# A change to a kernel

A Trainium2 kernel in raw Bass. Each change is traced through the code before it is run; then its result is given, and at the end why.

## The inputs

From the reference program:

~~~python
kernel_name = 'mk_xattn_ffn_d1_seqx_r2_d8ec2c'
~~~

The reference program's inputs, by name, type and shape:

~~~text
x: float32 [8, 100, 512]
ctx_1024: float32 [8, 722, 512]
L0_xattn_in_proj_w: float32 [1536, 512]
L0_xattn_in_proj_b: float32 [1536]
L0_xattn_out_proj_w: float32 [512, 512]
L0_xattn_out_proj_b: float32 [512]
L0_xattn_wq: float32 [512, 512]
L0_xattn_bq: float32 [512]
L0_xattn_wk: float32 [512, 512]
L0_xattn_bk: float32 [512]
L0_xattn_wv: float32 [512, 512]
L0_xattn_bv: float32 [512]
L0_xattn_w1: float32 [2048, 512]
L0_xattn_b1: float32 [2048]
L0_xattn_w2: float32 [512, 2048]
L0_xattn_b2: float32 [512]
L0_xattn_g1: float32 [512]
L0_xattn_be1: float32 [512]
L0_xattn_g2: float32 [512]
L0_xattn_be2: float32 [512]
L0_xattn_g3: float32 [512]
L0_xattn_be3: float32 [512]
L0_ffn_Wg: float32 [512, 8]
L0_ffn_w1: float32 [512, 2048]
L0_ffn_w2: float32 [2048, 512]
~~~

## The kernel

This version passes the check below. Parts that the changes do not touch are left out, as marked.

~~~python
from contextlib import ExitStack
import concourse.bass as bass
from concourse import mybir
F32 = mybir.dt.float32
F32R = mybir.dt.float32r
ALU = mybir.AluOpType
ACT = mybir.ActivationFunctionType
AX = mybir.AxisListType
P = 128
B, T, D = 8, 100, 512
M = 722
FF = 2048
NE = 8
N = B * T
HALF = N // 2
HB = B // 2
KC = D // P
MC = (M + P - 1) // P
MH = M // 2
MW = MH + 1
ML = M - (MC - 1) * P
# ... lines 22 to 26 left out
SCALE = 1.0 / float(D) ** 0.5
WARM_UP = 11
U_Q, U_K, U_VO, S_CQ, S_CK, U_A, U_CV = range(7)
U_F = 7
# ... lines 31 to 37 stand in the diff
         + [(U_A, 0), (U_A, 1), (U_CV, 0), (U_CV, 1)])
for _first in (U_F, U_M):
    _up, _down = [[_first + 2 * j + i for j in range(NF)] for i in range(2)]
# ... lines 41 to 50 left out
POS = {nh: i for i, nh in enumerate(ORDER)}
LAST = {n: max(POS[n, 0], POS[n, 1]) for n in range(NU) if (n, 0) in POS}
SLOT = [{U_Q: 0, U_K: 1, U_VO: 3, S_CQ: 0, S_CK: 1, U_A: 0, U_CV: 1, U_F: 0, U_F + 1: 1}.get(
# ... lines 54 to 57 left out
assert len(SPLIT_AT) == len(LOADED) - 3
STRASSEN = (U_F + 2, U_F + 4, U_M + 2, U_M + 4, U_M + 6)
PARTED = U_M + 2
PRODUCTS = 14
MOVED = {U_F + 3: POS[U_F + 2, 0], U_F + 5: POS[U_F + 3, 1], U_M + 5: POS[U_M + 3, 1], U_M + 7: POS[U_M + 5, 1]}
assert all(POS[_n, 1] == POS[_n, 0] + 1 for _n in STRASSEN if _n != PARTED)
SPLIT_AT = {at: n for at, n in SPLIT_AT.items() if n not in STRASSEN and n not in MOVED}
assert not any(at in SPLIT_AT for at in MOVED.values())
SPLIT_AT.update({at: n for n, at in MOVED.items()})
BLOCKS_AT = {(U_F, 1): (U_F + 2, [[], [], [], [0, 1, 2, 3, 4]]), (U_F + 1, 1): (U_F + 2, [[5, 6], [], [], []]),
             (U_F + 3, 0): (U_F + 4, [[0, 1], [2, 3], [4], [5]]), (U_F + 3, 1): (U_F + 4, [[6], [], [], []]),
             (U_M, 0): (U_M + 2, [[], [0, 1], [], [2]]), (U_M, 1): (U_M + 2, [[], [3, 4], [5], [6]]),
             (U_M + 3, 0): (U_M + 4, [[0, 1], [2], [], [3]]), (U_M + 3, 1): (U_M + 4, [[4, 5, 6], [], [], []]),
             (U_M + 5, 0): (U_M + 6, [[0, 1], [2, 3], [4, 5], [6]])}
# ... lines 72 to 78 stand in the diff
POOL_UNITS = (U_Q, S_CQ, S_CK, U_CV, U_F, U_F + 1, U_F + 2, U_M, U_M + 1)
C_BQ, C_BK, C_BV, C_BO, C_CBQ, C_CBK, C_CBV, C_B1 = 0, 4, 8, 12, 16, 20, 24, 28
C_B2, C_G1, C_E1, C_G2, C_E2, C_WG = 44, 48, 52, 56, 60, 64
C_ALL = C_WG + KC * NE
# ... lines 83 to 93 stand in the diff
        return KC
    return 2 if h == 0 else len(HANDED) - 2
def gemm_count(n, h, e):
    return sum(groups(m, p) for m, p in ORDER[:POS[n, h]]) + e + 1
def gemm_through(n):
    m, h = ORDER[LAST[n]]
    return gemm_count(m, h, groups(m, h) - 1)
def part_of(n, i):
    first = handed(n, 0)
    return (0, i) if i < first else (1, i - first)
def act_count(n, h, e):
    if n in STRASSEN:
        h, e = part_of(n, HANDED.index((h, e)))
    return sum(handed(m, p) for m, p in ORDER[:POS[n, h]] if act_writes(m)) + e + 1
# ... lines 108 to 112 left out
    return KINDS[n] in ("fp32", "relu_bias", "down_first")
def build(nc, x, ctxt, ctxn, wvo, wts, consts, g3, be3, out):
    with ExitStack() as ctx:
        def sem(name):
            return ctx.enter_context(nc.semaphore(name))
        base = 16512
        at = {}
# ... lines 120 to 124 left out
        def sb(name, region, offset, shape, dt=F32):
            return nc.alloc_sbuf_tensor_at(name, shape, dt, offset=at[region] + offset)
        HS = KC * HALF * 4
        def halves(name, region, dt=F32R, start=0, step=2 * HS):
            return [sb(name + str(h), region, start + step * h, [P, KC, HALF], dt) for h in range(2)]
        XH = halves("XH", "X")
        XL = halves("XL", "X", start=HS)
        XS = halves("XS", "X", F32)
        xn = [sb("xn%d" % h, "R3", HB * D * 4 * h, [T, HB, D]) for h in range(2)]
        qT = halves("qT", "R1", F32)
        kT = halves("kT", "R1", F32, HS)
# ... lines 136 to 138 left out
        XK = [sb("XK%d" % h, "R1", 2 * HS + HS * h, [P, KC, HALF]) for h in range(2)]
# ... lines 140 to 153 left out
        sprob = [sb("sprob%d" % h, "R5", 1600 * h, [T, HB, T]) for h in range(2)]
        sprobT = [sb("sprobT%d" % h, "R5", 3200 + 1600 * h, [T, HB, T]) for h in range(2)]
# ... lines 156 to 161 left out
        cnR = sb("cnR", "R6", KC * M * 4, [P, MC, D])
        cnR1 = sb("cnR1", "W", KC * M * 4, [P, 2, D])
        wat = [("W", 0), ("W", 16384), ("R6", 0), ("R5", 8192)]
        WH = [sb("WH%d" % i, r, o, [P, KC, D], F32R) for i, (r, o) in enumerate(wat)]
        WL = [sb("WL%d" % i, r, o + 8192, [P, KC, D], F32R) for i, (r, o) in enumerate(wat)]
        WR = sb("WR", "W", 32768, [P, KC, D])
        WRK = sb("WRK", "R6", KC * M * 4, [P, KC, D])
        XF = [sb("XF0", "R6", 16384, [P, KC, HALF]), sb("XF1", "R2", 2 * HS, [P, KC, HALF])]
        TH = sb("TH", "R4", 0, [P, 8, HALF], F32R)
        TL = [sb("TL0", "R4", 2 * HS, [P, 6, HALF], F32R), sb("TL1", "R2", 3 * HS, [P, 2, HALF], F32R)]
        TS = [sb("TS0", "R4", 2 * HS, [P, 6, HALF]), sb("TS1", "R2", 3 * HS, [P, 2, HALF])]
        WXH = [sb("WXH0", "R5", 8192, [P, 3, 2, D // 2], F32R), sb("WXH1", "R2", 2 * HS, [P, 3, 2, D // 2], F32R)]
        WXL = [sb("WXL0", "R5", 14336, [P, 3, 2, D // 2], F32R), sb("WXL1", "R6", 16384, [P, 3, 2, D // 2], F32R)]
# ... lines 175 to 180 stand in the diff
        off = [0]
        def small(name, shape, dt=F32):
# ... lines 183 to 189 left out
        cst = small("cst", [P, C_ALL])
        u_o = sb("u_o", "R2", 16384, [P, D])
        u_q = sb("u_q", "R2", 25600, [P, D])
        u_k = sb("u_k", "R2", 27648, [P, D])
# ... lines 194 to 196 left out
        ones1 = small("ones1", [P, 1])
        wgS = small("wgS", [P, KC, 2 * NE], F32R)
        vob = small("vob", [P, KC])
# ... lines 200 to 211 left out
        gl, gtop, gexp = [sb(name, "R5", o, [T, B, NE]) for name, o in (("gl", 7296), ("gtop", 7552), ("gexp", 7808))]
        gsm = small("gsm", [T, 8, B])
        assert off[0] <= 2976, off[0]
        ps = ctx.enter_context(nc.psum_tensor("ps", [P, 8, 512], F32))
# ... lines 216 to 220 left out
        wk_loaded = sem("wk_loaded")
# ... lines 222 to 235 left out
        w_high = sem("w_high")
        w_low = sem("w_low")
# ... lines 238 to 244 stand in the diff
        vo_made = sem("vo_made")
        vo_high, vo_low = sem("vo_high"), sem("vo_low")
        vo_bias, vob_ready = sem("vo_bias"), sem("vob_ready")
# ... lines 248 to 251 left out
        gemm_done = sem("gemm_done")
        act_evac, dve_evac = sem("act_evac"), sem("dve_evac")
# ... lines 254 to 260 left out
        x_high, x_ready = sem("x_high"), sem("x_ready")
        s_scores, s_max, s_exp, s_norm = sem("s_scores"), sem("s_max"), sem("s_exp"), sem("s_norm")
# ... lines 263 to 267 left out
        u_o_ready, u_q_ready, u_k_ready = sem("u_o_ready"), sem("u_q_ready"), sem("u_k_ready")
# ... lines 269 to 287 left out
        def half(t, h, k):
            return t[h][:, k, :]
# ... lines 290 to 304 left out
        def wait_cn_loaded(eng, b, i):
# ... lines 306 to 309 left out
            else:
                eng.wait_ge(cn_loaded[i], (16 if i < 2 else 48) * (b + 1))
        def wait_w_low(eng, n, k):
            if n == U_VO:
                eng.wait_ge(vo_low, k + 1)
                return
            if n == U_A:
                eng.wait_ge(qk_low, k + 1)
                return
            here = n in POOL_UNITS
            before = KC * sum((m in POOL_UNITS) == here for m in WHOLE[:WHOLE.index(n)])
            if n == U_Q and k >= KC // 2:
                eng.wait_ge(w0_low, k - KC // 2 + 1)
                return
            if n == U_M and k == KC - 1:
                eng.wait_ge(um_low, 1)
# ... lines 326 to 335 stand in the diff
            if b >= 1 and i == 2:
                eng.wait_ge(cn_low_pool, b)
            else:
                eng.wait_ge(cn_low, i + 1 if b == 0 else 3 + 2 * (b - 1) + i + 1)
        def bank(n, h, e):
            return e % 2 if (n, h) == (U_CV, 0) else e
        def raw(ap):
            return ap.bitcast(F32)
        def blocks(n, i):
# ... lines 345 to 347 left out
            ks, es = [(0, 0), (2, 0), (2, D // 2), (0, D // 2)][i]
            return [w[SLOT[n]][:, ks:ks + 2, es:es + D // 2] for w in (WH, WL, WS)]
        def raw_block(ks, es):
            return WR[:, 2 * ks:2 * ks + 2, es * D // 2:(es + 1) * D // 2]
# ... lines 352 to 357 stand in the diff
            return gemm_count(n, 0, i) if i < first else gemm_count(n, 1, i - first)
        def product_banks(n):
            return [0, 2, 4, 6, 0, 2, 4] if n == PARTED else [4, 0, 2, 6, 0, 4, 6]
        def wait_block_low(eng, n, i):
            if n == PARTED and i < 3:
                eng.wait_ge(block_low_pool, i + 1)
                return
            at = STRASSEN.index(n)
            on_pool = 3 if at >= STRASSEN.index(PARTED) else 0
            eng.wait_ge(block_low, 7 * at + i + 1 - on_pool)
        operand = {}
        for n in range(NU):
            operand[n] = (XH, XL)
# ... lines 371 to 391 left out
        def _(sp):
# ... lines 393 to 413 left out
            def load_weights(n):
# ... lines 415 to 418 left out
                elif LOADED[i - 1] in STRASSEN:
                    at = STRASSEN.index(LOADED[i - 1])
                    sp.wait_ge(block_sum, 4 * (at + 1))
                    wait_block_low(sp, LOADED[i - 1], 2)
                else:
                    if LOADED[i - 1] == U_M:
                        wait_w_low(sp, U_M, KC - 2)
                    wait_w_low(sp, LOADED[i - 1], KC - 1)
                if n == S_CK:
                    sp.wait_ge(u_q_ready, 1)
                elif n == U_CV:
                    sp.wait_ge(u_k_ready, 1)
                sp.dma_start(WR[:, :, :], wts[i]).then_inc(weights_loaded, 16)
            def load_ct(b):
                for i in range(2):
                    if b == 3:
                        sp.wait_ge(gemm_done, gemm_through(U_A))
                    elif b >= 1:
                        sp.wait_ge(ct_low, 2 * ct_prior(b) + i + 1)
                    sp.dma_start(raw_ct(b, i),
                                 ctxt[b, 2 * P * i:2 * P * (i + 1), :].rearrange("(k p) m -> p k m", p=P)
# ... lines 440 to 447 stand in the diff
                    elif i == 0 and b >= 3:
                        wait_cn_low(sp, b - 2, i)
# ... lines 450 to 457 left out
                    if i == 2:
                        rows = (MC - 1) * P
                        sp.dma_start(cnR[0:MLA, MC - 1, :], ctxn[b, rows:rows + MLA, :]).then_inc(cn_loaded[i], 16)
                        sp.dma_start(cnR[MLA:ML, MC - 1, :], ctxn[b, rows + MLA:M, :]).then_inc(cn_loaded[i], 16)
# ... lines 462 to 507 left out
        def _(pool):
# ... lines 509 to 520 left out
            def split_weights(n, chunks=range(KC)):
                for k in chunks:
                    pool.wait_ge(w_high, KC * WHOLE.index(n) + k + 1)
                    pool.tensor_tensor(WL[SLOT[n]][:, k, :], WR[:, k, :], raw(WH[SLOT[n]][:, k, :]),
                                       ALU.subtract).then_inc(w_low_pool, 1)
# ... lines 526 to 537 left out
            def sum_blocks(n):
# ... lines 539 to 549 left out
                a11, a12, a21, a22 = raw_block(0, 0), raw_block(1, 0), raw_block(0, 1), raw_block(1, 1)
                s2, s3, s1, s4 = [blocks(n, i)[2] for i in range(3, 7)]
# ... lines 552 to 557 left out
            def sum_features(f):
                if f == 0:
                    pool.wait_ge(x_ready, 24)
# ... lines 561 to 564 left out
                t2, t3, t4, t1 = [sums(t)[2] for t in range(4)]
                pool.tensor_tensor(t1, b12, b11, ALU.subtract).then_inc(feature_sum, 1)
                pool.wait_ge(feature_sum, 4 * f + 1)
                pool.tensor_tensor(t2, b22, t1, ALU.subtract).then_inc(feature_sum, 1)
                pool.wait_ge(feature_sum, 4 * f + 2)
                pool.tensor_tensor(t4, t2, b21, ALU.subtract).then_inc(feature_sum, 1)
                pool.tensor_tensor(t3, b22, b12, ALU.subtract).then_inc(feature_sum, 1)
            split_o(1)
            inverse_deviation(0, 0)
# ... lines 574 to 585 stand in the diff
            split_weights(S_CK)
            inverse_deviation(2, 0)
            inverse_deviation(3, 1)
            pool.wait_ge(to_feat, 16)
            for t in (ctH[1], ctL[1]):
                pool.memset(t[:, :, M:724].bitcast(F32), 0.0).then_inc(pads_set, 1)
            for t in prob:
                pool.memset(t[:, M:MC * P], 0.0).then_inc(pads_set, 1)
            split_weights(U_CV)
            for b in range(1, B):
                split_cn(b, 2)
            split_weights(U_F)
# ... lines 598 to 624 left out
        def _(pe):
            def unit(n, h, groups=range(KC), chunks=range(KC)):
                at = POS[n, h]
                mh, ml = operand[n]
                for e in groups:
                    pn, ph = ORDER[at - 1]
# ... lines 631 to 634 left out
                    elif (n, h) == (U_CV, 1):
                        if e < 2:
                            pe.wait_ge(dve_evac, dve_count(U_CV, 0, e + 2))
                        elif e == 2:
# ... lines 639 to 644 stand in the diff
                            pe.wait_ge(first_copied, 2 * at_parted + e + 1)
                        else:
                            pe.wait_ge(before_relu, 8 * at_parted + e - 1)
                    elif pn == PARTED:
                        pe.wait_ge(before_relu, 8 * STRASSEN.index(PARTED) + e + 3)
                    elif pn in STRASSEN:
                        if e < 2:
                            pe.wait_ge(before_relu, 8 * STRASSEN.index(pn) + e + 3)
                        else:
                            pe.wait_ge(two_summed, 2 * STRASSEN.index(pn) + e - 1)
                    elif at >= 1:
                        if frees_on_act(pn):
                            pe.wait_ge(act_evac, act_count(pn, ph, e))
                        else:
                            pe.wait_ge(dve_evac, dve_count(pn, ph, e))
                    dst = ps[:, bank(n, h, e), 0:HALF]
# ... lines 661 to 676 left out
            def strassen(n, products=range(7)):
# ... lines 678 to 681 left out
                def b(h, k):
                    return XH[h][:, k:k + 2, :], XL[h][:, k:k + 2, :]
                moving = [b(0, 0), b(0, 2), sums(0), sums(1), sums(2), sums(3), b(1, 2)]
                for i in products:
# ... lines 686 to 688 left out
                    for e in range(2):
# ... lines 690 to 698 left out
                        if n == PARTED:
# ... lines 700 to 707 left out
                            else:
                                pe.wait_ge(two_summed, 2 * at + e + 1)
                        elif i in (0, 3) and at >= 1:
                            pe.wait_ge(before_relu, 8 * at)
# ... lines 712 to 715 left out
                        elif i == 4:
                            pe.wait_ge(before_relu, 8 * at + e + 1)
                        elif i == 5:
                            pe.wait_ge(first_copied, 2 * at + e + 1)
                        elif i == 6:
                            pe.wait_ge(three_summed, 2 * at + e + 1)
                        cols = slice(e * P, (e + 1) * P)
                        for k in range(2):
                            pe.matmul(dst, ah[:, k, cols], bh[:, k, :], start=(k == 0), stop=False)
# ... lines 725 to 730 stand in the diff
                mh, ml = operand[n]
                for c in range(2):
                    cols = slice(c * HALF // 2, (c + 1) * HALF // 2)
                    dst = ps[:, e if c == 0 else 0, cols]
                    pe.wait_ge(dve_evac, dve_count(pn, ph, e) if c == 0 else dve_count(n, h, 0))
                    for k in range(KC):
                        wh = WH[SLOT[n]][:, k, e * P:(e + 1) * P]
                        wl = WL[SLOT[n]][:, k, e * P:(e + 1) * P]
                        pe.matmul(dst, wh, mh[h][:, k, cols], start=(k == 0), stop=False)
                        pe.matmul(dst, wh, ml[h][:, k, cols], start=False, stop=False)
                        mm = pe.matmul(dst, wl, mh[h][:, k, cols], start=False, stop=(k == KC - 1))
                    mm.then_inc(gemm_done, 1)
            def to_features(i, h, tiles):
# ... lines 744 to 746 left out
                first = 0 if i == 0 and h == 0 else 4
                for k in range(KC):
                    for j in range(HB):
                        mm = pe.transpose(ps[:, first + k, j * T:(j + 1) * T], tiles[:, j, k * P:(k + 1) * P],
                                          ident[0:T, 0:T])
                    mm.then_inc(to_feat, 1)
            def to_tokens(i, h, n, src, chunks=range(KC)):
                for k in chunks:
# ... lines 755 to 757 left out
                    for j in range(HB):
# ... lines 759 to 766 left out
                        elif h == 1:
                            pe.wait_ge(x_ready, 8 * i + j + 1)
                            if i == 3:
                                pe.wait_ge(x_copied, j + 1)
                        else:
                            pe.wait_ge(x_ready, 8 * min(i, 4))
                        mm = pe.transpose(ps[0:T, 4 + j, k * P:(k + 1) * P], src[h][:, k, j * T:(j + 1) * T],
                                          ident[:, :])
# ... lines 775 to 782 stand in the diff
                        mm = pe.matmul(ps[0:T, 4 + h, cols], qT[h][:, k, cols], kT[h][:, k, cols],
                                       start=(k == 0), stop=(k == KC - 1))
                mm.then_inc(s_scores, 1)
# ... lines 786 to 789 left out
            def combine_low(k):
# ... lines 791 to 797 left out
                for e in range(KC):
                    mm = pe.matmul(ps[:, 4 + e, :], VH[:, k, e * P:(e + 1) * P], OL[:, k, :], start=False,
                                   stop=(k == KC - 1))
# ... lines 801 to 810 stand in the diff
                wait_w_low(pe, S_CK, k)
                qh, ql = WH[SLOT[S_CQ]], WL[SLOT[S_CQ]]
                kh, kl = WH[SLOT[S_CK]], WL[SLOT[S_CK]]
                if k == 0:
                    pe.wait_ge(gv_ready, 2)
                for e in groups:
                    if k == 0:
                        pe.wait_ge(dve_evac, dve_count(U_VO, 1, e))
                    dst, cols = ps[:, e, :], slice(e * P, (e + 1) * P)
                    pe.matmul(dst, qh[:, k, cols], kh[:, k, :], start=(k == 0), stop=False)
                    pe.matmul(dst, qh[:, k, cols], kl[:, k, :], start=False, stop=False)
                    mm = pe.matmul(dst, ql[:, k, cols], kh[:, k, :], start=False, stop=(k == KC - 1))
                    if k == KC - 1:
                        mm.then_inc(qk_made, 1)
            def combine_cross_bias(g, u, ready):
                pe.wait_ge(ready, 1)
                pe.wait_ge(dve_evac, dve_count(U_VO, 1, g))
                for e in range(KC):
                    mm = pe.matmul(ps[:, g, HALF + e:HALF + e + 1], u[:, e * P:(e + 1) * P], ones1[:, :],
                                   start=True, stop=True)
                mm.then_inc(gv_made, 1)
            def self_prob_transpose(h):
                pe.wait_ge(s_norm, h + 1)
                if h == 1:
                    pe.wait_ge(vob_ready, 1)
                for j in range(HB):
                    mm = pe.transpose(ps[0:T, 6 + h, j * T:(j + 1) * T], sprob[h][:, j, :], ident[0:T, 0:T])
                mm.then_inc(s_probT, 1)
            def self_attend(h):
# ... lines 840 to 846 stand in the diff
                        mm = pe.matmul(ps[:, k, j * T:(j + 1) * T], tok[:, HB * h + j, k * P:(k + 1) * P],
                                       sprobT[h][:, j, :], start=True, stop=True)
                    mm.then_inc(s_att, 1)
            def key_bias_columns():
                pe.wait_ge(x_ready, 16)
                for b in range(B):
                    if b % HB == 0:
                        pe.wait_ge(key_ready, b // HB + 1)
                    mm = pe.matmul(ps[0:T, 6, b:b + 1], keyX[b // HB][:, b % HB * T:(b % HB + 1) * T], ones1[:, :],
                                   start=True, stop=True)
                mm.then_inc(c_col, 1)
# ... lines 858 to 918 left out
            def gate_columns():
                pe.wait_ge(g_rows_sb, 2)
                for b in range(B):
                    mm = pe.transpose(ps[0:T, 6, 2 * NE * b:2 * NE * (b + 1)], glog[:, b * T:(b + 1) * T],
# ... lines 923 to 937 left out
            for _ in range(WARM_UP):
# ... lines 939 to 941 left out
                combine_low(k)
            combine_high(KC - 1)
# ... lines 944 to 958 stand in the diff
            unit(U_VO, 0, [3])
            self_attend(1)
# ... lines 961 to 963 left out
            combine_cross_bias(1, u_q, u_q_ready)
# ... lines 965 to 1021 left out
            strassen(PARTED, range(2, 7))
# ... lines 1023 to 1026 left out
            to_tokens(4, 1, NU - 1, acc, [0, 1, 2])
            last_group()
            to_tokens(4, 1, NU - 1, acc, [3])
# ... lines 1030 to 1042 stand in the diff
                    act.wait_ge(ct_low, 2 * B)
                    wait_cn_low(act, B - 2, 0)
                if k == 0 and BEFORE[n] is not None:
                    act.wait_ge(gemm_done, gemm_through(BEFORE[n]))
                elif k == 0 and SLOT[n] == 2:
# ... lines 1048 to 1054 stand in the diff
                    act.wait_ge(to_feat, 16)
                if b >= 2:
                    act.wait_ge(c_scores, b - 1)
                act.activation(ctH[b % 2][:, 2 * i:2 * i + 2, 0:M], raw_ct(b, i), ACT.Copy).then_inc(ct_high, 1)
            def split_cn(b, i):
# ... lines 1060 to 1062 left out
                act.activation(cnH[:, 2 * i:2 * i + 2, :], raw_cn(b, i), ACT.Copy).then_inc(cn_high, 1)
            def unit(n, h, groups=range(KC)):
                for e in groups:
                    src = ps[:, bank(n, h, e), 0:HALF]
                    kind = KINDS[n]
# ... lines 1068 to 1076 stand in the diff
                        col = C_B1 + KC * ((n - U_F) // 2) + e
                        act.activation(half(AT, h, e), src, ACT.Relu, bias=cst[:, col:col + 1])
                        act.activation(half(AH, h, e), src, ACT.Relu,
                                       bias=cst[:, col:col + 1]).then_inc(act_evac, 1)
                    elif kind == "relu":
                        act.activation(half(AH, h, e), src, ACT.Relu).then_inc(act_evac, 1)
                    elif kind == "down_first":
                        act.activation(half(acc, h, e), src, ACT.Copy).then_inc(act_evac, 1)
                    if POS[n, h] in SPLIT_AT:
                        for k in [[0, 1], [2], [3], []][e]:
                            split_weights(SPLIT_AT[POS[n, h]], k)
                    if (n, h) in SUMS_AT:
                        f, here = SUMS_AT[n, h]
                        for t in here[e]:
                            act.wait_ge(feature_sum, 4 * f + (3 if t == 0 else 4))
                            hi, _, whole = sums(t)
                            act.activation(hi, whole, ACT.Copy).then_inc(feature_high, 1)
                    if (n, h) in BLOCKS_AT:
                        m, here = BLOCKS_AT[n, h]
                        for i in here[e]:
                            split_block(m, i)
            def split_block(n, i):
                at = STRASSEN.index(n)
# ... lines 1100 to 1162 left out
            def self_exp(h):
                act.wait_ge(s_max, h + 1)
                for j in range(HB):
                    b = HB * h + j
                    ex = act.activation(sprob[h][:, j, :], ps[0:T, 4 + h, j * T:(j + 1) * T], ACT.Exp,
                                        bias=snb[:, b:b + 1], scale=SCALE, accum_out=ssum[:, b:b + 1])
                ex.then_inc(s_exp, 1)
            def self_normalise(h):
                act.wait_ge(s_rec, h + 1)
                for j in range(HB):
                    b = HB * h + j
                    nm = act.activation(sprob[h][:, j, :], sprob[h][:, j, :], ACT.Copy, scale=srec[:, b:b + 1])
                nm.then_inc(s_norm, 1)
# ... lines 1176 to 1209 left out
            def split_vo(k):
                act.wait_ge(v_loaded[k], 16)
                act.activation(VH[:, k, :], VR[:, k, :], ACT.Copy).then_inc(v_high, 1)
                act.wait_ge(o_loaded[k], 16)
                act.activation(OH[:, k, :], OR[:, k, :], ACT.Copy).then_inc(o_high, 1)
# ... lines 1215 to 1217 left out
            split_weights(U_Q, 0)
            split_weights(U_Q, 1)
            norm_features(0, 0)
            split_weights(U_Q, 2)
            split_weights(U_Q, 3)
            for e in range(KC):
                act.wait_ge(vo_made, e + 1)
                act.activation(WH[SLOT[U_VO]][:, e, :], ps[:, 4 + e, :], ACT.Copy).then_inc(vo_high, 1)
# ... lines 1226 to 1250 stand in the diff
            self_attended(1)
            normalise(1, 0, tiles[0])
# ... lines 1253 to 1256 left out
            for e in range(KC):
# ... lines 1258 to 1260 left out
                act.activation(WH[SLOT[U_A]][:, e, :], ps[:, e, :], ACT.Copy).then_inc(qk_high, 1)
# ... lines 1262 to 1346 left out
        def _(dve):
            steps = [0]
            def settle(ins):
                steps[0] += 1
                ins.then_inc(dve_step, 1)
# ... lines 1352 to 1359 stand in the diff
                dve.tensor_tensor(ctL[b % 2][:, 2 * i:2 * i + 2, 0:M], raw_ct(b, i),
                                  raw(ctH[b % 2][:, 2 * i:2 * i + 2, 0:M]), ALU.subtract).then_inc(ct_low, 1)
            def split_cn(b, i):
                dve.wait_ge(cn_high, 3 * b + i + 1)
                dve.tensor_tensor(cnL[:, 2 * i:2 * i + 2, :], raw_cn(b, i),
                                  raw(cnH[:, 2 * i:2 * i + 2, :]), ALU.subtract).then_inc(cn_low, 1)
            def unit(n, h, groups=range(KC)):
                for e in groups:
                    src = ps[:, bank(n, h, e), 0:HALF]
                    kind = KINDS[n]
                    if act_writes(n) and dve_writes(n):
                        dve.wait_ge(act_evac, act_count(n, h, e))
                    elif dve_writes(n):
                        dve.wait_ge(gemm_done, gemm_count(n, h, e))
# ... lines 1374 to 1482 left out
            def bias_product(u, w, col, n, ready, chunks=range(KC)):
                for k in chunks:
                    if n is not None:
                        dve.wait_ge(w_high, KC * WHOLE.index(n) + k + 1)
                    b = cst[:, col + k:col + k + 1]
                    if k == 0:
                        ins = dve.tensor_scalar(u[:, :], w[:, 0, :], b, None, ALU.mult)
                    else:
                        ins = dve.scalar_tensor_tensor(out=u[:, :], in0=w[:, k, :], scalar=b, in1=u[:, :],
                                                       op0=ALU.mult, op1=ALU.add)
                    if k < KC - 1:
                        settle(ins)
                    else:
                        ins.then_inc(ready, 1)
# ... lines 1497 to 1553 left out
            def self_max(h):
                dve.wait_ge(s_scores, h + 1)
                settle(dve.tensor_reduce(smx[:, HB * h:HB * (h + 1)],
                                         ps[0:T, 4 + h, 0:HALF].rearrange("p (j s) -> p j s", j=HB), AX.X, ALU.max))
                dve.tensor_scalar(snb[:, HB * h:HB * (h + 1)], smx[:, HB * h:HB * (h + 1)], -SCALE, None,
                                  ALU.mult).then_inc(s_max, 1)
            def self_normalise(h):
                dve.wait_ge(s_exp, h + 1)
                dve.reciprocal(srec[:, HB * h:HB * (h + 1)], ssum[:, HB * h:HB * (h + 1)]).then_inc(s_rec, 1)
# ... lines 1563 to 1670 left out
            for k in range(KC // 2, KC):
                dve.wait_ge(w_high, k + 1)
                dve.tensor_tensor(WL[SLOT[U_Q]][:, k, :], WR[:, k, :], raw(WH[SLOT[U_Q]][:, k, :]),
                                  ALU.subtract).then_inc(w0_low, 1)
            for e in range(KC):
                dve.wait_ge(vo_high, e + 1)
# ... lines 1677 to 1704 stand in the diff
            unit(U_VO, 0, [2])
            bias_product(u_k, WR, C_CBQ, S_CK, u_k_ready, [1])
            unit(U_VO, 0, [3])
            bias_product(u_k, WR, C_CBQ, S_CK, u_k_ready, [2, 3])
# ... lines 1709 to 1861 left out
~~~

## The check

Each version is built for the chip and then run in the instruction-level simulator with its race detector on. The run must end, and the outputs must be finite and agree with the reference within bounds. A version can fail by a data race, a semaphore race, a deadlock, NaN or inf, wrong values, a read of memory that it has not written, or a refusal by the build. The simulator fills memory that was never written with NaN and refuses most reads of bytes that still belong to an earlier tile.

## Change 1, to the kernel above

~~~diff
--- before.py
+++ after.py
@@ -31,7 +31,7 @@
 U_M = U_F + 2 * NF
 NU = U_M + 2 * NF
 LOADED = [n for n in range(NU) if n not in (U_VO, U_A)]
-KINDS = (["fp32", "fp32", "residual", None, None, "split", "residual"]
+KINDS = (["fp32", "key", "residual", None, None, "split", "residual"]
          + ["relu_bias", "down_residual"] + ["relu_bias", "down_add"] * (NF - 1)
          + ["relu", "down_first"] + ["relu", "down_add"] * (NF - 1))
 ORDER = ([(U_Q, 0), (U_K, 0), (U_Q, 1), (U_K, 1), (U_VO, 0), (U_VO, 1)]
@@ -72,7 +72,7 @@
 SUMS_AT = {(U_F + 1, 1): (0, [[], [0], [1], [2, 3]]),
            (U_M + 1, 1): (1, [[0], [1], [2], [3]])}
 HANDED = [(0, 0), (0, 1), (0, 2), (0, 3), (1, 2), (1, 3), (1, 0), (1, 1)]
-WHOLE = [n for n in LOADED if n not in STRASSEN]
+WHOLE = [n for n in LOADED if n not in STRASSEN and n != U_K]
 assert all(POS[n, 0] > at for at, n in SPLIT_AT.items() if n in LAST)
 for _n in (U_K, U_CV, U_F + 1):
     SPLIT_AT = {at: n for at, n in SPLIT_AT.items() if n != _n}
@@ -83,11 +83,11 @@
 def act_writes(n):
     return KINDS[n] in ("fp32", "split", "relu_bias", "relu", "down_first")
 def dve_writes(n):
-    return KINDS[n] not in ("fp32", "down_first")
+    return KINDS[n] not in ("fp32", "key", "down_first")
 def groups(n, h):
-    if n not in STRASSEN:
+    if n not in STRASSEN and n != U_K:
         return KC
-    first = 2 if n == PARTED else 5
+    first = 2 if n in (PARTED, U_K) else 5
     return 2 * first if h == 0 else PRODUCTS - 2 * first
 def handed(n, h):
     if n != PARTED:
@@ -175,6 +175,14 @@
         WXS = [sb("WXS0", "R5", 14336, [P, 3, 2, D // 2]), sb("WXS1", "R6", 16384, [P, 3, 2, D // 2])]
         WS = [sb("WS%d" % i, r, o + 8192, [P, KC, D]) for i, (r, o) in enumerate(wat[:3])]
         mid = sb("mid", "R5", 20480, [P, 2, HALF])
+        X0 = sb("X0", "R5", 0, [P, KC, HALF])
+        KXH = sb("KXH", "R2", 0, [P, 3, 2, D // 2], F32R)
+        KXL = sb("KXL", "R2", 18432, [P, 3, 2, D // 2], F32R)
+        KXS = sb("KXS", "R2", 18432, [P, 3, 2, D // 2])
+        kmid = sb("kmid", "R6", KC * M * 4, [P, 2, HALF])
+        KTL = sb("KTL", "R6", KC * M * 4 + 3200, [P, 2, HALF], F32R)
+        KTS = sb("KTS", "R6", KC * M * 4 + 3200, [P, 2, HALF])
+        KT2 = sb("KT2", "R6", KC * M * 4 + 6400, [P, 2, HALF])
         VH, VL = [sb(name, "R4", o, [P, KC, D], F32R) for name, o in (("VH", 0), ("VL", 8192))]
         OH, OL = [sb(name, "R1", o, [P, KC, D], F32R) for name, o in (("OH", 0), ("OL", 8192))]
         VR, OR = [sb(name, "R2", o, [P, KC, D]) for name, o in (("VR", 0), ("OR", 8192))]
@@ -238,7 +246,12 @@
         w_low_pool = sem("w_low_pool")
         w0_low = sem("w0_low")
         um_low = sem("um_low")
-        wk_low_pool = sem("wk_low_pool")
+        k_sum, k_high, k_low = sem("k_sum"), sem("k_high"), sem("k_low")
+        k_x0 = sem("k_x0")
+        k_tsum, k_tsum_pool = sem("k_tsum"), sem("k_tsum_pool")
+        k_thigh, k_tlow = sem("k_thigh"), sem("k_tlow")
+        k_first, k_two, k_three, k_four = sem("k_first"), sem("k_two"), sem("k_three"), sem("k_four")
+        k_out = sem("k_out")
         v_high, v_low = sem("v_high"), sem("v_low")
         o_high, o_low = sem("o_high"), sem("o_low")
         o_low_pool = sem("o_low_pool")
@@ -326,10 +339,7 @@
                 return
             if here and n > U_M:
                 before -= 1
-            if n == U_K and k >= KC // 2:
-                eng.wait_ge(wk_low_pool, k - KC // 2 + 1)
-                return
-            if n not in (U_Q, U_K):
+            if here and n != U_Q:
                 before -= KC // 2
             eng.wait_ge(w_low_pool if here else w_low, before + k + 1)
         def wait_cn_low(eng, b, i):
@@ -352,6 +362,22 @@
         def sums(t):
             lo, whole = [w[0][:, 2 * t:2 * t + 2, :] if t < 3 else w[1][:, :, :] for w in (TL, TS)]
             return TH[:, 2 * t:2 * t + 2, :], lo, whole
+        def key_block(i):
+            if i >= 4:
+                return [w[:, i - 4, :, :] for w in (KXH, KXL, KXS)]
+            ks, es = [(0, 0), (2, 0), (2, D // 2), (0, D // 2)][i]
+            return [w[SLOT[U_K]][:, ks:ks + 2, es:es + D // 2] for w in (WH, WL, WS)]
+        def raw_key_block(ks, es):
+            return WRK[:, 2 * ks:2 * ks + 2, es * D // 2:(es + 1) * D // 2]
+        def key_sums(t):
+            lo, whole = [w[0][:, 2 * t:2 * t + 2, :] if t < 3 else w[1][:, :, :]
+                         for w in ((TL[0], KTL), (TS[0], KTS))]
+            if t == 0:
+                whole = KT2[:, :, :]
+            return TH[:, 2 * t:2 * t + 2, :], lo, whole
+        def key_done(i, e):
+            return gemm_count(U_K, 0, 2 * i + e) if i < 2 else gemm_count(U_K, 1, 2 * (i - 2) + e)
+        KEY_BANKS = [0, 2, 4, 6, 0, 2, 6]
         def product(n, i, e):
             first = groups(n, 0)
             i = 2 * i + e
@@ -440,8 +466,7 @@
                                  ).then_inc(ct_loaded[ct_place(b)[0]][i], 16)
             def load_cn(b, pieces=range(3)):
                 if b == 0:
-                    wait_w_low(sp, U_K, KC // 2 - 1)
-                    wait_w_low(sp, U_K, KC - 1)
+                    sp.wait_ge(k_out, 8)
                 for i in pieces:
                     if i == 0 and b == 2:
                         sp.wait_ge(gemm_done, gemm_through(U_A))
@@ -574,12 +599,26 @@
             pool.wait_ge(tok_ready, HB)
             split_o(3)
             split_weights(U_Q, range(KC // 2))
-            for k in range(KC // 2, KC):
-                pool.wait_ge(w_high, KC * WHOLE.index(U_K) + k + 1)
-                pool.tensor_tensor(WL[SLOT[U_K]][:, k, :], WRK[:, k, :], raw(WH[SLOT[U_K]][:, k, :]),
-                                   ALU.subtract).then_inc(wk_low_pool, 1)
+            a11, a12, a21, a22 = [raw_key_block(*at) for at in ((0, 0), (1, 0), (0, 1), (1, 1))]
+            s2, s3, s1, s4 = [key_block(i)[2] for i in range(3, 7)]
+            pool.wait_ge(wk_loaded, 16)
+            pool.tensor_tensor(s1, a21, a22, ALU.add).then_inc(k_sum, 1)
+            pool.wait_ge(k_sum, 1)
+            pool.tensor_tensor(s2, s1, a11, ALU.subtract).then_inc(k_sum, 1)
             inverse_deviation(1, 1)
-            pool.wait_ge(vo_made, KC)
+            pool.wait_ge(k_sum, 2)
+            pool.tensor_tensor(s4, a12, s2, ALU.subtract).then_inc(k_sum, 1)
+            pool.tensor_tensor(s3, a11, a21, ALU.subtract).then_inc(k_sum, 1)
+            pool.wait_ge(x_ready, KC)
+            for i in range(2):
+                ks = slice(2 * i, 2 * i + 2)
+                pool.tensor_tensor(X0[:, ks, :], raw(XH[0][:, ks, :]), raw(XL[0][:, ks, :]), ALU.add).then_inc(k_x0, 1)
+            pool.wait_ge(k_tsum, 2)
+            pool.wait_ge(k_x0, 2)
+            t2, t3, t4, t1 = [key_sums(t)[2] for t in range(4)]
+            pool.tensor_tensor(t3, t2, X0[:, 0:2, :], ALU.subtract).then_inc(k_tsum_pool, 1)
+            pool.tensor_tensor(t4, t2, X0[:, 2:4, :], ALU.subtract).then_inc(k_tsum_pool, 1)
+            pool.wait_ge(s_scores, 1)
             for t in (ctH[0], ctL[0]):
                 pool.memset(t[:, :, M:724].bitcast(F32), 0.0).then_inc(pads_set, 1)
             split_weights(S_CQ)
@@ -639,6 +678,11 @@
                             pe.wait_ge(c_att_sb, B)
                         else:
                             pe.wait_ge(c_attT_low, B)
+                    elif (n, h) == (U_Q, 1):
+                        if e < 2:
+                            pe.wait_ge(k_first, e + 1)
+                        else:
+                            pe.wait_ge(k_out, e - 1)
                     elif (pn, ph) == (PARTED, 0):
                         at_parted = STRASSEN.index(PARTED)
                         if e < 2:
@@ -725,6 +769,34 @@
                             pe.matmul(dst, ah[:, k, cols], bl[:, k, :], start=False, stop=False)
                             mm = pe.matmul(dst, al[:, k, cols], bh[:, k, :], start=False, stop=(k == 1))
                         mm.then_inc(gemm_done, 1)
+            def key_products(products):
+                def b(h, k):
+                    return XH[h][:, k:k + 2, :], XL[h][:, k:k + 2, :]
+                moving = [b(0, 0), b(0, 2)] + [key_sums(t) for t in range(4)] + [b(1, 2)]
+                for i in products:
+                    block_of = [0, 1, 3, 4, 2, 5, 6][i]
+                    ah, al = key_block(block_of)[:2]
+                    bh, bl = moving[i][:2]
+                    for e in range(2):
+                        dst = ps[:, KEY_BANKS[i] + e, 0:HALF]
+                        if e == 0:
+                            pe.wait_ge(k_low, block_of + 1)
+                            if 2 <= i < 6:
+                                pe.wait_ge(k_tlow, [1, 3, 4, 2][i - 2])
+                        if i < 2:
+                            pe.wait_ge(act_evac, act_count(U_Q, 0, 2 * i + e))
+                        elif i < 4:
+                            pe.wait_ge(k_tsum, 2)
+                        elif i < 6:
+                            pe.wait_ge(act_evac, act_count(U_Q, 1, 2 * (i - 4) + e))
+                        else:
+                            pe.wait_ge(k_three, e + 1)
+                        cols = slice(e * P, (e + 1) * P)
+                        for k in range(2):
+                            pe.matmul(dst, ah[:, k, cols], bh[:, k, :], start=(k == 0), stop=False)
+                            pe.matmul(dst, ah[:, k, cols], bl[:, k, :], start=False, stop=False)
+                            mm = pe.matmul(dst, al[:, k, cols], bh[:, k, :], start=False, stop=(k == 1))
+                        mm.then_inc(gemm_done, 1)
             def last_group():
                 n, h, e = NU - 1, 1, KC - 1
                 pn, ph = ORDER[POS[n, h] - 1]
@@ -775,8 +847,9 @@
                         if k == KC - 1 or (i, h, k) == (4, 1, KC - 2):
                             mm.then_inc(to_tok, 1)
             def self_scores(h):
-                pe.wait_ge(act_evac, act_count(U_K, h, KC - 1))
-                pe.wait_ge(x_ready, 2 * KC)
+                pe.wait_ge(act_evac, act_count(U_Q, h, KC - 1))
+                pe.wait_ge(k_out, 4 * (h + 1))
+                pe.wait_ge(k_two, 2)
                 for j in range(HB):
                     cols = slice(j * T, (j + 1) * T)
                     for k in range(KC):
@@ -801,10 +874,10 @@
                     if k == KC - 1:
                         mm.then_inc(vo_made, 1)
             def combine_bias():
-                pe.wait_ge(x_ready, 2 * KC)
+                pe.wait_ge(k_out, 6)
                 pe.wait_ge(u_o_ready, 1)
                 for e in range(KC):
-                    mm = pe.matmul(ps[:, 7, e:e + 1], u_o[:, e * P:(e + 1) * P], ones1[:, :], start=True, stop=True)
+                    mm = pe.matmul(ps[:, 3, e:e + 1], u_o[:, e * P:(e + 1) * P], ones1[:, :], start=True, stop=True)
                 mm.then_inc(vo_bias, 1)
             def combine_cross(k, groups=range(KC)):
                 wait_w_low(pe, S_CQ, k)
@@ -840,7 +913,9 @@
                 pe.wait_ge(s_probT_sb, h + 1)
                 for k in range(KC):
                     if h == 0:
-                        pe.wait_ge(act_evac, act_count(U_K, 1, k))
+                        pe.wait_ge(k_out, 8)
+                        if k == KC - 1:
+                            pe.wait_ge(vob_ready, 1)
                     else:
                         pe.wait_ge(dve_evac, dve_count(U_VO, 0, k))
                     for j in range(HB):
@@ -944,15 +1019,16 @@
             to_features(0, 0, tiles[0])
             combine_low(KC - 1)
             unit(U_Q, 0)
-            unit(U_K, 0, [0])
+            key_products([0])
             to_features(0, 1, tiles[1])
-            unit(U_K, 0, [1, 2, 3])
+            key_products([1])
             unit(U_Q, 1)
+            key_products([2, 3, 4, 5])
             self_scores(0)
-            unit(U_K, 1)
-            self_prob_transpose(0)
+            key_products([6])
             combine_bias()
             self_scores(1)
+            self_prob_transpose(0)
             self_attend(0)
             unit(U_VO, 0, [0, 1, 2])
             self_prob_transpose(1)
@@ -1030,13 +1106,10 @@
         @block.scalar
         def _(act):
             def split_weights(n, k):
-                raw_weights = WRK if n == U_K else WR
                 if n == U_Q and k == 0:
                     act.wait_ge(w0_loaded, 16)
                 elif n == U_Q and k == 2:
                     act.wait_ge(weights_loaded, 16)
-                elif n == U_K:
-                    act.wait_ge(wk_loaded, 16)
                 elif k == 0:
                     act.wait_ge(weights_loaded, 16 * LOADED.index(n))
                 if k == 0 and n == U_F:
@@ -1048,7 +1121,7 @@
                     act.wait_ge(ct_low, 2 * B)
                     for i in (1, 2):
                         wait_cn_low(act, B - 1, i)
-                act.activation(WH[SLOT[n]][:, k, :], raw_weights[:, k, :], ACT.Copy).then_inc(w_high, 1)
+                act.activation(WH[SLOT[n]][:, k, :], WR[:, k, :], ACT.Copy).then_inc(w_high, 1)
             def split_ct(b, i):
                 wait_ct_loaded(act, b, i)
                 if b == 1:
@@ -1068,9 +1141,8 @@
                     if act_writes(n):
                         act.wait_ge(gemm_done, gemm_count(n, h, e))
                     if kind == "fp32":
-                        dst, col = (qT, C_BQ) if n == U_Q else (kT, C_BK)
-                        act.activation(half(dst, h, e), src, ACT.Identity,
-                                       bias=cst[:, col + e:col + e + 1]).then_inc(act_evac, 1)
+                        act.activation(half(qT, h, e), src, ACT.Identity,
+                                       bias=cst[:, C_BQ + e:C_BQ + e + 1]).then_inc(act_evac, 1)
                     elif kind == "split":
                         act.activation(half(AH, h, e), src, ACT.Identity, bias=gv[:, e:e + 1]).then_inc(act_evac, 1)
                     elif kind == "relu_bias":
@@ -1226,25 +1298,53 @@
             act.wait_ge(consts_loaded, 16)
             act.activation(wgS[:, :, 0:NE], cst[:, C_WG:C_ALL].rearrange("p (k e) -> p k e", k=KC),
                            ACT.Copy).then_inc(small_high, 1)
-            for k in range(KC):
-                split_weights(U_K, k)
+            def split_key(i):
+                hi, _, src = key_block(i)
+                if i < 3:
+                    act.wait_ge(wk_loaded, 16)
+                    src = raw_key_block([0, 1, 1][i], [0, 0, 1][i])
+                else:
+                    act.wait_ge(k_sum, {3: 3, 4: 4, 5: 1, 6: 3}[i])
+                act.activation(hi, src, ACT.Copy).then_inc(k_high, 1)
+            def split_key_sum(t):
+                if t in (0, 3):
+                    act.wait_ge(k_tsum, 1 if t == 3 else 2)
+                else:
+                    act.wait_ge(k_tsum_pool, t)
+                hi, _, whole = key_sums(t)
+                act.activation(hi, whole, ACT.Copy).then_inc(k_thigh, 1)
+            split_key(0)
+            split_key(1)
+            split_key(2)
             unit(U_Q, 0, [0, 1, 2])
             normalise(0, 1, tiles[1])
             unit(U_Q, 0, [3])
-            unit(U_K, 0, [0])
+            split_key(3)
+            act.wait_ge(k_sum, 4)
+            act.wait_ge(k_low, 3)
+            for e in range(2):
+                act.wait_ge(gemm_done, key_done(0, e))
+                act.activation(kmid[:, e, :], ps[:, KEY_BANKS[0] + e, 0:HALF], ACT.Copy).then_inc(k_first, 1)
             norm_features(0, 1)
-            unit(U_K, 0, [1, 2, 3])
+            for i in (4, 5, 6):
+                split_key(i)
+            split_key_sum(0)
+            unit(U_Q, 1, [0])
+            split_key_sum(3)
+            unit(U_Q, 1, [1])
+            split_key_sum(1)
+            split_key_sum(2)
+            unit(U_Q, 1, [2, 3])
+            self_exp(0)
             split_ct(0, 0)
-            unit(U_Q, 1)
-            self_exp(0)
-            split_ct(0, 1)
-            unit(U_K, 1, [0])
             self_normalise(0)
-            unit(U_K, 1, [1, 2, 3])
+            for k in range(KC):
+                split_weights(S_CQ, k)
             self_probT(0)
             self_exp(1)
             self_attended(0)
             self_normalise(1)
+            split_ct(0, 1)
             unit(U_VO, 0, [0, 1, 2])
             self_probT(1)
             unit(U_VO, 0, [3])
@@ -1352,8 +1452,7 @@
                 dve.wait_ge(dve_step, steps[0])
             def split_weights(n, k):
                 dve.wait_ge(w_high, KC * WHOLE.index(n) + k + 1)
-                raw_weights = WRK if n == U_K else WR
-                dve.tensor_tensor(WL[SLOT[n]][:, k, :], raw_weights[:, k, :], raw(WH[SLOT[n]][:, k, :]),
+                dve.tensor_tensor(WL[SLOT[n]][:, k, :], WR[:, k, :], raw(WH[SLOT[n]][:, k, :]),
                                   ALU.subtract).then_inc(w_low, 1)
             def split_ct(b, i):
                 dve.wait_ge(ct_high, 2 * b + i + 1)
@@ -1677,28 +1776,78 @@
                 dve.tensor_tensor(WL[SLOT[U_VO]][:, e, :], ps[:, 4 + e, :], raw(WH[SLOT[U_VO]][:, e, :]),
                                   ALU.subtract).then_inc(vo_low, 1)
             statistics(1, None)
-            split_weights(U_K, 0)
-            split_weights(U_K, 1)
+            def split_key(i):
+                dve.wait_ge(k_high, i + 1)
+                hi, lo, whole = key_block(i)
+                whole = raw_key_block([0, 1, 1][i], [0, 0, 1][i]) if i < 3 else whole
+                dve.tensor_tensor(lo, whole, raw(hi), ALU.subtract).then_inc(k_low, 1)
+            def split_key_sum(t, n):
+                dve.wait_ge(k_thigh, n)
+                hi, lo, whole = key_sums(t)
+                dve.tensor_tensor(lo, whole, raw(hi), ALU.subtract).then_inc(k_tlow, 1)
+            def key_add(i, e, dst, other, done, op=ALU.add, col=None):
+                dve.wait_ge(gemm_done, key_done(i, e))
+                src = ps[:, KEY_BANKS[i] + e, 0:HALF]
+                if op == ALU.subtract:
+                    src, other = other, src
+                if col is not None:
+                    dve.scalar_tensor_tensor(out=dst, in0=src, scalar=cst[:, C_BK + col:C_BK + col + 1], in1=other,
+                                             op0=ALU.add, op1=op).then_inc(done, 1)
+                else:
+                    dve.tensor_tensor(dst, src, other, op).then_inc(done, 1)
+            split_key(0)
+            split_key(1)
+            split_key(2)
             normalise(0, 1, tiles[1])
+            split_key(3)
             norm_features(0, 1)
+            t2, _, _, t1 = [key_sums(t)[2] for t in range(4)]
+            dve.wait_ge(k_x0, 1)
+            dve.wait_ge(k_sum, 4)
+            dve.tensor_tensor(t1, ps[:, 4:6, 0:HALF], X0[:, 0:2, :], ALU.subtract).then_inc(k_tsum, 1)
+            dve.wait_ge(k_tsum, 1)
+            dve.tensor_tensor(t2, ps[:, 6:8, 0:HALF], t1, ALU.subtract).then_inc(k_tsum, 1)
+            for e in range(2):
+                dve.wait_ge(k_first, e + 1)
+                key_add(1, e, half(kT, 0, e), kmid[:, e, :], k_out, col=e)
+            for i in (4, 5, 6):
+                split_key(i)
+            split_key_sum(0, 1)
+            split_key_sum(3, 2)
+            split_key_sum(1, 3)
+            split_key_sum(2, 4)
             dve.wait_ge(small_high, 1)
             dve.tensor_tensor(wgS[:, :, NE:2 * NE], cst[:, C_WG:C_ALL].rearrange("p (k e) -> p k e", k=KC),
                               raw(wgS[:, :, 0:NE]), ALU.subtract).then_inc(small_low, 1)
-            unit(U_K, 0)
-            split_ct(0, 0)
-            unit(U_Q, 1)
-            bias_product(u_o, OR, C_BV, None, u_o_ready)
+            for e in range(2):
+                key_add(2, e, kmid[:, e, :], kmid[:, e, :], k_two)
+            for e in range(2):
+                dve.wait_ge(k_two, e + 1)
+                key_add(3, e, half(kT, 1, 2 + e), kmid[:, e, :], k_three)
+            for e in range(2):
+                dve.wait_ge(k_three, e + 1)
+                key_add(4, e, half(kT, 0, 2 + e), half(kT, 1, 2 + e), k_out, ALU.subtract, 2 + e)
+            bias_product(u_o, OR, C_BV, None, u_o_ready, [0, 1])
+            for e in range(2):
+                key_add(5, e, kmid[:, e, :], kmid[:, e, :], k_four)
+                key_add(5, e, half(kT, 1, 2 + e), half(kT, 1, 2 + e), k_out, col=2 + e)
+            bias_product(u_o, OR, C_BV, None, u_o_ready, [2, 3])
+            self_max(0)
+            for e in range(2):
+                dve.wait_ge(k_four, e + 1)
+                key_add(6, e, half(kT, 1, e), kmid[:, e, :], k_out, col=e)
+            self_normalise(0)
+            dve.wait_ge(vo_bias, 1)
+            dve.tensor_tensor(vob[:, :], ps[:, 3, 0:KC], cst[:, C_BO:C_BO + KC], ALU.add).then_inc(vob_ready, 1)
             settle(dve.tensor_tensor(qk[:, :], cst[:, C_CBQ:C_CBQ + KC], cst[:, C_CBK:C_CBK + KC], ALU.mult))
             dve.tensor_reduce(qks[:, 0:1], qk[:, :], AX.X, ALU.add).then_inc(qks_ready, 1)
-            self_max(0)
-            self_normalise(0)
-            split_ct(0, 1)
-            bias_product(u_q, WR, C_CBK, S_CQ, u_q_ready)
-            dve.wait_ge(vo_bias, 1)
-            dve.tensor_tensor(vob[:, :], ps[:, 7, 0:KC], cst[:, C_BO:C_BO + KC], ALU.add).then_inc(vob_ready, 1)
             self_max(1)
+            bias_product(u_q, WR, C_CBK, S_CQ, u_q_ready, [0, 1])
             self_attended(0)
             self_normalise(1)
+            bias_product(u_q, WR, C_CBK, S_CQ, u_q_ready, [2, 3])
+            split_ct(0, 0)
+            split_ct(0, 1)
             dve.wait_ge(vob_ready, 1)
             unit(U_VO, 0, [0, 1])
             bias_product(u_k, WR, C_CBQ, S_CK, u_k_ready, [0])
~~~

### Trace

1. The diff, hunk by hunk.
 - `KINDS[U_K]` becomes "key". `WHOLE` drops U_K. `dve_writes` excludes "key". `groups(U_K, h)` becomes 4 and 10.
 - New tiles: X0 (R5), KXH/KXL/KXS (R2), kmid/KTL/KTS/KT2 (R6).
 - New semaphores `k_*`; `wk_low_pool` goes, and `wait_w_low` changes its offset.
 - Helpers `key_block`, `key_sums`, `key_done`, `KEY_BANKS`.
 - `load_cn(0)` waits on `k_out` 8.
 - Pool makes the sums of W and X; its pad memset waits on `s_scores`.
 - PE gets `key_products`, a (U_Q, 1) bank wait, new waits in `self_scores` and `self_attend`, and the bias in bank 3.
 - ACT and DVE get splits and combinations in a new order; S_CQ is split explicitly.

2. Algebra. Pool gives s1=a21+a22, s2=s1-a11, s4=a12-s2, s3=a11-a21. DVE gives t1=b12-b11 and t2=b22-t1. Pool's `t3 = t2 - X0[0:2]` is b22-b12, and t4=t2-b21. The products in order are a11·b11, a12·b21, s2·t2, s3·t3, a22·t4, s1·t1, s4·b22.
 `key_add` yields c11=P0+P1, U2=P0+P2, U3=U2+P3, c21=U3+bias-P4 (the swap puts PSUM last), U4=U2+P5, c22=U3+P5, c12=U4+P6. These are the right quadrants, with bias columns e, 2+e, 2+e, e. The one dependency on unseen code is that PSUM banks 4..7 equal the final features of half 1, without a gain applied in `norm_features`. Those lines are left out.

3. Counts. PE runs U_Q,0 (gemm_done 1..4), products 0,1 (5..8), U_Q,1 (9..12), products 2..6 (13..22). `key_done(1,1)` is 4+3+1=8, `key_done(2,0)` is 13, `key_done(6,1)` is 22. This matches `ORDER`. `k_out` gets 2 each from adds 1, 4, 5 and 6. So 4 covers kT0, 6 covers the bank 3 read of product 5, and 8 covers kT1.

4. Are the split weights in place hazards? KXS and KXL share R2 18432..24576, and WS[1] shares with WL[1]. Block 3 (s2) waits `k_sum` 3, which follows s4's read of s2. Block 5 (s1) is split after ACT's `act.wait_ge(k_sum, 4)`. Order of `k_high` is 0..6, the same as DVE's `k_high, i + 1`. Closed.

5. X sums. ACT splits t=0,3,1,2, DVE waits `k_thigh` 1..4 in that order, and PE's `[1, 3, 4, 2]` maps t=0,1,2,3 rightly. t2's low part goes to TL[0] while the whole lives in KT2, so Pool's later reads of t2 are safe.

6. Overlays. WRK is R6 11552..19744; kmid is 11552..14752, KTS 14752..17952, KT2 17952..21152. ACT writes kmid after `k_sum` 4 and `k_low` 3; DVE writes KTS after `k_sum` 4 and its own block reads, which followed `k_high` 3. All WRK readers are thus done before kmid is written, and those on Pool and ACT before KTS; DVE's own block reads need a wait that shows them done, likely in the left-out `norm_features`. cnR loads wait `k_out` 8, after every kmid and KTL read. KXH (R2 0..6144) lies on VR, whose readers precede `vo_made`. OR (8192..16384) and u_o (16384..18432) are untouched. X0 (R5 0..6400) lies on sprob and sprobT; `self_exp(0)` follows `s_scores` 1, after product 4, which needed Pool's t4. Closed.

7. TH and TL[0] lie in R4 over VH/VL. `split_key_sum` follows `vo_made` 4. The ct pads and `split_ct(0, 0)` come after `s_scores` 1, when products 2..5 have finished; product 6 reads XH/XL only. Matmuls complete in order, as the Trainium skill's "TensorE: Matmul & The Clock Gate" states. Closed.

8. PSUM banks.
 - Products 0,1 take 0..3 after `act_evac` of U_Q,0.
 - U_Q,1 takes 0,1 after `k_first` 1,2 and 2,3 after `k_out` 1,2.
 - Products 2,3 take 4..7 after `k_tsum` 2.
 - Product 4 and 5 wait for `act_evac` of U_Q,1, groups 0..3.
 - Product 6 takes 6,7 after `k_three`.
 - Scores use banks 4,5 after `k_two` 2.
 - The bias in bank 3 waits `k_out` 6, and `self_attend(0)` at k=3 waits `vob_ready`.
 - The transpose into bank 6 follows `self_scores(1)`, hence `k_out` 8.
 No second engine meets a live bank.
 DVE operands: each `tensor_tensor` or `scalar_tensor_tensor` has at most one PSUM input, as "PSUM — Partial Sum Buffer" in the Trainium skill requires.

9. DVE read-after-write. kmid written by add 2 is guarded by `k_two`, kT1 by `k_three`, kmid by `k_four`, t1 by `k_tsum` 1. That meets the warning that DRAIN alone is not enough. u_o's second half follows a `settle`.

10. `w_low` arithmetic. U_Q puts 2 on `w_low_pool`; S_CQ then has before = 4-2 = 2. DVE units lose U_K from `WHOLE` and lose the subtraction. Consistent. In `load_weights`, `LOADED[i-1]` is U_K for S_CQ; the general branch would call `WHOLE.index(U_K)` and raise, but an earlier branch in lines 415 to 418 is left out, and WR was not U_K's buffer, so a branch for this case is plausible. Not decided by the printed lines.

11. Does every later unit find a counter for its predecessor? (U_VO, 0) has pn = U_K. "key" is not in the `frees_on_act` list, so the general `else` would wait `dve_evac` at `dve_count(U_K, 1, e)`. "key" is not in `dve_writes` either, so if `dve_count` sums as `act_count` does, that wait is e+1, and the first `dve_evac` comes from U_VO,0 itself: a self-wait. The branch heading this chain (lines 631 to 634) is left out. Banks 0..3 are rewritten by `self_attend(0)` just before this unit, so a dedicated branch is plausible; the diff adds one for (U_Q, 1), the other unit that follows U_K. The printed lines do not show the branch missing.

12. Progress. ACT reaches kmid after `k_low` 3, which DVE gives before `normalise(0, 1)`. DVE's t1 needs `k_x0` from Pool, whose own wait is `x_ready` 4, behind the W sums and `inverse_deviation(1, 1)` in Pool's order. Product 5 needs U_Q,1 group 3, which ACT evacuates after `split_key_sum(2)`, fed by Pool. DVE finishes add 5 and u_o before `self_max(0)`; PE's `combine_bias` follows product 6, whose waits are met. ACT splits S_CQ before `self_exp(1)`, and DVE's u_q comes after. No cycle is visible.

13. Weighing. Algebra, counts, overlays and banks all close. The riskiest new access is kmid/KTS over WRK, closed on ACT by `act.wait_ge(k_sum, 4)` with `k_low` 3, and on DVE by `k_sum` 4 against Pool's reads and `k_high` 3 against ACT's. What remains is the unseen branch for (U_VO, 0), which would give a deadlock if absent, the unseen branch in `load_weights` for S_CQ, and the unseen body of `norm_features`. On the printed lines the forecast is a pass.

Verdict before the run: it passes the check (chance of passing: 62 in 100).

### Result

The version passed the check. It also gave the right result on a Trainium2 chip.

## Why change 1 passed

A near version failed with a data race:

~~~text
RaceCondition: Single-core race (core 0)
WRITE(WL1_109) without proper synchronization with prior op READ(WS1_128) which is Pool instruction #19, but this WRITE is only synchronized with Pool instructions through #18.
Prior Instruction I-385 :  PL TensorTensor wait:S[k_sum]>=2 out=[dt.float32@KXS_134_set+1024:[[1536, 128], [1, 512]]] in=[dt.float32@WRK_113_set+1024:[[2048, 128], [512, 2], [1, 256]], dt.float32@WS1_128_set+256:[[2048, 128], [512, 2], [1, 256]]] op=AluOpType.subtract  update:S[k_sum]++1
[cut]
~~~

From that version to this one:

~~~diff
--- before.py
+++ after.py
@@ -183,4 +183,5 @@
         KTL = sb("KTL", "R6", KC * M * 4 + 3200, [P, 2, HALF], F32R)
         KTS = sb("KTS", "R6", KC * M * 4 + 3200, [P, 2, HALF])
+        KT2 = sb("KT2", "R6", KC * M * 4 + 6400, [P, 2, HALF])
         VH, VL = [sb(name, "R4", o, [P, KC, D], F32R) for name, o in (("VH", 0), ("VL", 8192))]
         OH, OL = [sb(name, "R1", o, [P, KC, D], F32R) for name, o in (("OH", 0), ("OL", 8192))]
@@ -372,4 +373,6 @@
             lo, whole = [w[0][:, 2 * t:2 * t + 2, :] if t < 3 else w[1][:, :, :]
                          for w in ((TL[0], KTL), (TS[0], KTS))]
+            if t == 0:
+                whole = KT2[:, :, :]
             return TH[:, 2 * t:2 * t + 2, :], lo, whole
         def key_done(i, e):
@@ -1302,5 +1305,5 @@
                     src = raw_key_block([0, 1, 1][i], [0, 0, 1][i])
                 else:
-                    act.wait_ge(k_sum, {3: 2, 4: 4, 5: 1, 6: 3}[i])
+                    act.wait_ge(k_sum, {3: 3, 4: 4, 5: 1, 6: 3}[i])
                 act.activation(hi, src, ACT.Copy).then_inc(k_high, 1)
             def split_key_sum(t):
@@ -1781,6 +1784,4 @@
             def split_key_sum(t, n):
                 dve.wait_ge(k_thigh, n)
-                if t == 0:
-                    dve.wait_ge(k_tsum_pool, 2)
                 hi, lo, whole = key_sums(t)
                 dve.tensor_tensor(lo, whole, raw(hi), ALU.subtract).then_inc(k_tlow, 1)
@@ -1812,6 +1813,6 @@
             for i in (4, 5, 6):
                 split_key(i)
+            split_key_sum(0, 1)
             split_key_sum(3, 2)
-            split_key_sum(0, 1)
             split_key_sum(1, 3)
             split_key_sum(2, 4)
~~~

The easiest place to break is the storage of s2. `key_block(3)` puts s2 in `WS[SLOT[U_K]]`, and WS1 and WL1 both start at `o + 8192`, so the low part that DVE writes in `split_key(3)` overwrites s2. Pool still needs s2 for `pool.tensor_tensor(s4, a12, s2, ALU.subtract)`. In this version ACT waits `k_sum` at `{3: 3, ...}[i]`. The third increment is s4's completion, and DVE's `dve.wait_ge(k_high, i + 1)` with i = 3 is met only by ACT's later copy. The overwrite therefore follows the last foreign read of s2.

The near version had `{3: 2, ...}`. Value 2 proves only that s2 was written. Its message names that read: I-385 on Pool waits `S[k_sum]>=2`, writes KXS at +1024 (block 6, s4), reads WS1 at +256 (block 3, s2) and makes the next `k_sum` increment. The racing WRITE(WL1_109) is not identified by id; it is likely the DVE subtraction of `split_key(3)`.

The rule, from the code and the message, is that overwriting bytes that another engine reads must wait for that engine's last read of them, not only for the producer. The KT2 storage and the reordered `split_key_sum` calls are separate from this race: the near version guarded the t2 overlay with `k_tsum_pool` 2, but its order gave `k_tlow` 1 to t=3, where PE's `[1, 3, 4, 2]` takes it for t=0.

The trace in hindsight. The forecast was right. Step 4 decided it: it closed exactly this pair with "Block 3 (s2) waits `k_sum` 3, which follows s4's read of s2". Step 13 ranked the kmid and KTS overlay as riskier, though the near version broke on the pair of step 4.

Step 7 is false in "product 6 reads XH/XL only": product 6 also reads its stationary block through `key_block(6)`, in KXH and KXL. Those lie in R2, so the R4 argument for TH and TL stands.

Steps 10 and 11 rested on left-out branches, and step 2 left `norm_features` open. The pass settles that the build does not raise at the `load_weights` case, that (U_VO, 0) does not deadlock, and that the values agree.

To carry over. When a low part is written over the whole it is split from, check that the wait before the split counts past the last other engine's read of that whole, not only past its production.
